# A change to a kernel

A Trainium2 kernel in Tile. Each change is traced through the code before it is run; then its result is given, and at the end why.

## The inputs

From the reference program:

~~~python
kernel_name = 'mk_cond_resid_d1_seqx_r2_324d77'
_drawn_inputs = setup_inputs
def setup_inputs(seed: int=0):
    np.random.seed(seed)
    _w = jnp.asarray
    def _rec_inputs():
        import jax
        import jax.numpy as jnp
        _rk = jax.random.key(seed)
        x = 7.22e-05 + 1 * jax.random.normal(jax.random.fold_in(_rk, 1), (16, 512, 1024), jnp.float32)
        _lenS = 512 - jax.random.randint(jax.random.fold_in(_rk, 7), (16,), 0, max(1, 512 // 4) + 1, jnp.int32)
        _lenS2 = 512 - jax.random.randint(jax.random.fold_in(_rk, 8), (16,), 0, max(1, 512 // 4) + 1, jnp.int32)
        cond_2048 = jax.random.bernoulli(jax.random.fold_in(_rk, 11), 0.5063, (16, 1024)).astype(jnp.float32)
        return (x, cond_2048)
    x, cond_2048 = _rec_inputs()
    def _L0_cond_setup():
        import jax, jax.numpy as jnp
        import numpy as np
        NH = 8
        NEG = -1e+30
        key = jax.random.key(seed)
        k1, k2, k3, k4 = jax.random.split(key, 4)
        B, D, T = (4, 512, 1024)
        x = jax.random.normal(k1, (B, D, T), dtype=jnp.float32)
        mask = jax.random.randint(k2, (B, T), 0, 2).astype(jnp.float32)
        lim = float(np.sqrt(6.0 / (D + D)))
        Wq = jax.random.uniform(k3, (D, D), dtype=jnp.float32, minval=-lim, maxval=lim)
        Wo = jax.random.uniform(k4, (D, D), dtype=jnp.float32, minval=-lim, maxval=lim)
        return {'x': x, 'mask': mask, 'Wq': Wq, 'Wo': Wo}
    _L0_cond_all = _L0_cond_setup()
    _L0_cond_in = {k: v for k, v in _L0_cond_all.items() if k in ('Wq', 'Wo')}
    del _L0_cond_all
    return {'x': x, 'cond_2048': cond_2048, 'L0_cond_Wq': _L0_cond_in['Wq'], 'L0_cond_Wo': _L0_cond_in['Wo']}
def setup_inputs(seed=0):
    import zlib
    import numpy as np
    out = dict(_drawn_inputs(seed))
    spreads = {}
    factors = {}
    for name, (base, spread) in spreads.items():
        noise = np.random.default_rng([zlib.crc32(name.encode()), seed]).standard_normal(out[name].shape)
        drawn = base * np.exp(spread * noise) if base else spread * noise
        out[name] = jnp.asarray(drawn.astype(out[name].dtype))
    for name, factor in factors.items():
        out[name] = (out[name] * factor).astype(out[name].dtype)
    return out
~~~

## The kernel

This version passes the check below. Parts that the changes do not touch are left out, as marked.

~~~python
from contextlib import ExitStack, contextmanager
import numpy as np
import concourse.bacc as bacc
import concourse.bass as bass
import concourse.tile as tile
from concourse import mybir
from concourse.bass_utils import run_bass_kernel_spmd
from concourse.masks import make_identity
F32 = mybir.dt.float32
F32R = mybir.dt.float32r
F16 = mybir.dt.float16
I32 = mybir.dt.int32
AF = mybir.ActivationFunctionType
ALU = mybir.AluOpType
AX = mybir.AxisListType
PS = bass.MemoryType.PSUM
P = 128
D = 512
T = 1024
H = 8
DK = 64
NP = H // 2
DC = D // P
TB = T // P
SCALE = 0.125
# ... lines 26 to 29 left out
HG = H // 2
# ... lines 31 to 38 left out
HPO = 300
FIRST = {544: 40, 528: 54, 512: 0}
class Fast:
    def __init__(self, ctx, tc, x, x_nat, mask_t, wq_t, wo_t, out):
        self.tc, self.nc = tc, tc.nc
        self.x, self.x_nat, self.out = x, x_nat, out
        self.B = B = x.shape[0] // T
        self.wide = [512 if b in (0, B - 2, B - 1) else C if b < 5 else 528 for b in range(B)]
        self.kept = [C if b < B - 2 else 512 for b in range(B)]
        pool = lambda name, bufs, **k: ctx.enter_context(tc.tile_pool(name=name, bufs=bufs, **k))
        self.const = pool("const", 1)
        self.one = pool("one", 1)
        self.dram = pool("dram", 8, space=bass.MemoryType.DRAM)
        self.ps_m = pool("ps_m", 2, space=PS)
# ... lines 53 to 64 stand in the diff
        self.src = {"q": wq_t, "o": wo_t}
        self.setup(mask_t)
    def sb(self, shape, dt, tag, bufs=1):
        return self.one.tile(shape, dt, tag=tag, bufs=bufs, name=tag)
    def pm(self, shape):
        return self.ps_m.tile(shape, F32, tag="m", name="pm")
    def setup(self, mask_t):
        nc, const = self.nc, self.const
        B = self.B
        fixed = self.fixed = lambda name, shape, dt=F32: const.tile(shape, dt, name=name)
        self.mt = fixed("mt", [P, B, TB])
        nc.sync.dma_start(out=self.mt, in_=mask_t)
        self.tri = fixed("tri", [P, P], F16)
# ... lines 78 to 80 left out
        self.on16 = fixed("on16", [P, P], F16)
        nc.vector.memset(self.on16, 1.0)
        def iota(name, shape, pattern, base=0, mult=0, dt=F32):
            t = fixed(name, shape, dt)
# ... lines 85 to 89 left out
        self.kk_kept = fixed("kk_kept", [P, NB - 1])
        for k, first in ((0, P), (4, C)):
            nc.gpsimd.iota(self.kk_kept[:, k:k + 4], pattern=[[P, 4]], base=first, channel_multiplier=0,
# ... lines 93 to 95 left out
        self.ident = fixed("ident", [P, P])
        make_identity(nc, self.ident)
        self.slot5 = iota("slot5", [P, 5], [[P, 5]], 0, 1)
        self.row = iota("row", [P, C - NMIN], [[1, C - NMIN]], NMIN, 0)
        self.n = fixed("n", [P, B])
        self.lo = fixed("lo", [P, B, TB], F16)
        self.oht = fixed("oht", [P, B, TB, NB], F16)
        self.hit = fixed("hit", [P, B, 5])
        self.npad = fixed("npad", [P, B])
        self.ok = fixed("ok", [P, B])
        self.cap = fixed("cap", [P, B])
# ... lines 107 to 110 left out
        self.given16 = fixed("given16", [P, B, TB], F16)
        self.act16 = fixed("act16", [P, B, TB], F16)
        self.rank = fixed("rank", [P, B])
        self.least = fixed("least", [P, 1])
        self.base = fixed("base", [P, B])
        self.first_row = fixed("first_row", [1, B], I32)
        self.qt = fixed("qt", [P, 2, HG, CT])
        self.number = iota("number", [P, B], [[1, B]], 0, 0)
        self.place = iota("place", [P, B], [[1, B]], -1, 0)
# ... lines 120 to 127 stand in the diff
            nc.gpsimd.memset(t[:, :, self.wide[0]:self.wide[0] + 2], 0.0)
        self.rcol = [fixed("rcol%d" % k, [P, P]) for k in range(2)]
# ... lines 130 to 138 stand in the diff
        nc.vector.tensor_reduce(self.low, self.ident.rearrange("p (r k t) -> p k r t", r=HG, k=2)[:, 1], AX.XY, ALU.add)
        self.sign = fixed("sign", [P, 1])
        nc.vector.tensor_scalar(self.sign, self.low, -2.0, 1.0, ALU.mult, ALU.add)
    def load(self, name, c, half=None, after=None):
        if name not in self.w:
            self.w[name] = tuple(self.fixed("w" + name + k, [P, DC, D], F16) for k in "hl")
        cols = slice(0, D) if half is None else slice(half * D // 2, (half + 1) * D // 2)
        raw = self.sb([P, D], F32, *(("xa", 13) if name == "q" else ("xi", 8)))[:, cols]
# ... lines 147 to 156 left out
    def order(self):
        nc, B = self.nc, self.B
        mh = self.given16
        nc.vector.tensor_scalar(mh, self.mt, 0.5, None, ALU.is_gt)
        pn = self.pm([P, B])
        for j in range(TB):
            nc.tensor.matmul(pn, lhsT=self.on16, rhs=mh[:, :, j], start=(j == 0), stop=(j == TB - 1))
        key = self.fixed("key", [P, B])
        nc.vector.scalar_tensor_tensor(key, pn, 32.0, self.number, ALU.mult, ALU.add)
        self.key = key
        nc.vector.tensor_reduce(self.least, key, AX.X, ALU.min)
# ... lines 168 to 170 left out
        with nc.allow_low_precision(reason="one of the terms is 0 or 1, the others are 0"):
            nc.vector.tensor_reduce(self.act16[:, 0], each, AX.X, ALU.add)
    def ranks(self):
        nc, B, key = self.nc, self.B, self.key
        more = self.sb([P, B, B], F16, "c", 4)
        nc.vector.tensor_tensor(more, key.unsqueeze(1).broadcast_to([P, B, B]), key.unsqueeze(2).broadcast_to([P, B, B]), ALU.is_gt)
        nc.vector.tensor_reduce(self.rank, more, AX.X, ALU.add)
    def placed(self, b0, b1):
        B, n = self.B, b1 - b0
# ... lines 180 to 183 left out
    def permute(self, b0, b1):
        nc, B, n = self.nc, self.B, b1 - b0
        at, mh = self.placed(b0, b1), self.given16
        each = self.sb([P, n, TB, B], F16, "hl", 2)
        nc.vector.tensor_tensor(each, at.unsqueeze(2).broadcast_to([P, n, TB, B]),
                                mh.rearrange("p b j -> p j b").unsqueeze(1).broadcast_to([P, n, TB, B]), ALU.mult)
        with nc.allow_low_precision(reason="one of the terms is 0 or 1, the others are 0"):
            nc.vector.tensor_reduce(self.act16[:, b0:b1], each, AX.X, ALU.add)
    def sources(self, b0, b1):
        nc, B, n = self.nc, self.B, b1 - b0
        base = self.base[:, b0:b1]
        who = self.placed(b0, b1)
        nc.vector.tensor_tensor(who, who, self.number.unsqueeze(1).broadcast_to([P, n, B]), ALU.mult)
        nc.vector.tensor_reduce(base, who, AX.X, ALU.add)
        nc.vector.tensor_copy(self.first_row[:, b0:b1], base[0:1, :])
        nc.vector.tensor_scalar(base, base, float(T), None, ALU.mult)
# ... lines 200 to 202 left out
    def slots(self, b0, b1):
        nc = self.nc
        B = b1 - b0
# ... lines 206 to 219 left out
        with self.tc.high_priority(offset=HPO):
            reads = [nc.vector.tensor_copy(n, pn),
# ... lines 222 to 243 left out
    def slots_of(self, b):
        nc = self.nc
        n = self.n[:, b:b + 1]
        mb = self.act16[:, b]
        whole, half = self.sb([P, 8, TB], F32, "c", 4), self.sb([P, TB, 2 * NB], F16, "c", 4)
        free, sign, put, base, slot, hi, far, lo = (whole[:, k] for k in range(8))
        ge, oh = half[:, :, :NB - 1], half[:, :, NB:]
        nc.vector.tensor_scalar(free, mb, -1.0, 1.0, ALU.mult, ALU.add)
        nc.vector.tensor_scalar(sign, mb, 2.0, -1.0, ALU.mult, ALU.add)
        nc.vector.tensor_tensor(put, self.tok, free, ALU.mult)
        pn = self.pm([P, 1])
        for j in range(TB):
            nc.tensor.matmul(pn, lhsT=self.on16, rhs=mb[:, j:j + 1], start=(j == 0), stop=(j == TB - 1))
        pr = self.pm([P, TB])
        nc.tensor.matmul(pr, lhsT=self.tri, rhs=mb, start=True, stop=False)
        for s in range(1, TB):
            self.pe = nc.tensor.matmul(pr[:, s:], lhsT=self.on16, rhs=mb[:, :TB - s], start=False, stop=(s == TB - 1)).ins
        nc.vector.tensor_copy(n, pn)
        nc.vector.scalar_tensor_tensor(base, free, n, put, ALU.mult, ALU.add)
        if b == 0:
            who = self.base[:, 0:1]
            nc.vector.scalar_tensor_tensor(who, n, -32.0, self.least, ALU.mult, ALU.add)
            nc.vector.tensor_copy(self.first_row[:, 0:1], who[0:1, :])
            nc.vector.tensor_scalar(who, who, float(T), None, ALU.mult)
        nc.vector.tensor_tensor(slot, sign, pr, ALU.mult)
        nc.vector.tensor_tensor(slot, slot, base, ALU.add)
        nc.vector.tensor_tensor(ge, slot.unsqueeze(2).broadcast_to([P, TB, NB - 1]),
                                self.kk_kept.unsqueeze(1).broadcast_to([P, TB, NB - 1]), ALU.is_ge)
        nc.vector.scalar_tensor_tensor(far, ge[:, :, 4], float(5 * P - C), slot, ALU.mult, ALU.add)
        nc.vector.tensor_reduce(hi, ge, AX.X, ALU.add)
        nc.vector.scalar_tensor_tensor(lo, hi, -float(P), far, ALU.mult, ALU.add)
        ol = self.st[b]["ol"] = self.sb([P, TB, P], F16, "tmp", 2)
        nc.vector.tensor_tensor(oh, hi.unsqueeze(2).broadcast_to([P, TB, NB]),
                                self.ionb.unsqueeze(1).broadcast_to([P, TB, NB]), ALU.is_equal)
        for j in range(TB):
            nc.vector.tensor_scalar(ol[:, j], self.io128, lo[:, j:j + 1], None, ALU.is_equal)
            if j == 2:
                nc.vector.tensor_tensor(self.oht[:, b], oh, self.tok.unsqueeze(2).broadcast_to([P, TB, NB]), ALU.mult)
# ... lines 282 to 284 left out
    def facts_sums(self, b0, b1):
        nc = self.nc
        B = b1 - b0
# ... lines 288 to 300 left out
        nc.vector.tensor_reduce(e, mb, AX.X, ALU.add)
# ... lines 302 to 304 left out
    def facts_end(self, b0, b1):
        nc = self.nc
        B = b1 - b0
# ... lines 308 to 311 left out
        with self.tc.high_priority(offset=HPO):
            self.seen(nc.vector.tensor_scalar(t, pe, float(T), None, ALU.is_equal))
# ... lines 314 to 320 left out
    def index(self, b):
# ... lines 322 to 330 left out
        self.seen(i)
        i = s["at"] = i.ins
        with self.behind(i):
# ... lines 334 to 339 left out
            A = s["A"] = self.wide[b]
# ... lines 341 to 345 left out
    def behind(self, *ins):
        with ExitStack() as st:
            for i in ins:
                st.enter_context(self.tc.issue_after(i))
            yield
    def once(self, dma, after):
        if after is not None:
            self.tc.add_manual_dep(dma.ins, after.name,
                                   mybir.DependencyInfo(mybir.DependencyClass.Sync, mybir.DependencyReason.DATA),
                                   reason="other transfers come first")
    def warm(self, n):
        t = self.ps_w.tile([P, 4, P], F32, tag="av", name="warm")
        with self.behind(self.pe):
            for _ in range(n):
                i = self.nc.tensor.matmul(t, lhsT=self.on16, rhs=self.on16.unsqueeze(1).broadcast_to([P, 4, P]), start=True, stop=True).ins
        self.pe = i
    def spot(self, n):
        return self.ps[:, 5, :n] if self.spots else self.pm([P, n])
    def spotted(self, i):
# ... lines 365 to 375 stand in the diff
                                   reason="the same banks")
    def other_banks(self, i, *others):
        for o in others:
            self.tc.declare_no_dep(i, o, reason="other banks")
    def post(self, transfer, before=None, urgent=True):
        if self.paced:
# ... lines 382 to 386 left out
    def later(self, f):
        if self.paced:
# ... lines 389 to 391 left out
    def issue(self):
        line = self.urgent or self.spare
        if line:
            before, transfer = line.pop(0)
# ... lines 396 to 401 left out
    def rows(self, idx, tile):
        n = idx.shape[0]
        with self.behind(*self.pool):
            dma = self.nc.gpsimd.indirect_dma_start(out=tile[:n], out_offset=None, in_=self.x,
                                                    in_offset=bass.IndirectOffsetOnAxis(ap=idx, axis=0))
        self.once(dma, self.beat)
# ... lines 408 to 411 left out
    def gather_now(self, b, j):
        s = self.st[b]
        if j < 4:
            s["xa"].append(self.rows(s["idx"][:, j:j + 1], self.sb([P, D], F32, "xa", 13)))
        else:
            s["xt"] = self.rows(s["idx"][:s["A"] - 512, 4:5], self.sb([P, D], F32, "xt"))
    def start(self, b):
        s = self.st[b] = {"xa": [], "xx": [], "v": [], "c": [], "nm": [], "corr": [], "xm": []}
        s["ms2"] = self.sb([P, 2 * DC], F32, "ms2", 4)
    def source(self, b):
        self.st[b]["row"] = self.nc.values_load(self.first_row[0:1, b:b + 1], engines=[mybir.EngineType.SP], min_val=0,
                                                max_val=self.B - 1, skip_runtime_bounds_check_because="a rank's batch is one of all")
    def load_half(self, b, k, after=None):
        c, h = k // 2, k % 2
        if k == 0:
            self.source(b)
        t = self.sb([P, C], F32, "p", 12)[:, :T // 2]
        src = self.x_nat[bass.ds(self.st[b]["row"], 1), c * P:(c + 1) * P, h * T // 2:(h + 1) * T // 2].rearrange("o p t -> (o p) t")
        self.once(self.nc.sync.dma_start(out=t, in_=src), after)
        self.st[b]["xm"].append(t)
    def sum_half(self, b, k):
        s = self.st[b]
        with self.behind(*self.exp):
            self.nc.scalar.activation(s["xm"][k], s["xm"][k], AF.Copy, accum_out=s["ms2"][:, k:k + 1])
    def sum_all(self, b, c, other):
        s = self.st[b]
        if not other:
            return self.sum_half(b, c)
        with self.behind(self.last_hl), self.nc.allow_low_precision(reason="float32"):
            self.nc.vector.tensor_reduce(s["ms2"][:, c:c + 1], s["xm"][c], AX.X, ALU.add)
    def load_all(self, b, c, after=None):
# ... lines 443 to 448 left out
    def xsplit(self, dst, src, scaled=False):
        nc = self.nc
        with self.tc.high_priority(offset=HPO):
# ... lines 452 to 468 left out
        nc, B = self.nc, self.B
# ... lines 470 to 478 left out
    def xt(self, b, k):
        nc, s = self.nc, self.st[b]
        A = s["A"]
        n = P if k < 4 else A - 512
        if n:
            x = s["xa"][k] if k < 4 else s["xt"]
            if b == 0:
                pt = self.ps_0.tile([P, 2, D], F32, tag="s", name="pss")[:, 0, :DC * n].rearrange("p (c n) -> p c n", c=DC)
            else:
                pt = self.pm([P, DC, n])
            for c in range(DC):
                self.pe = nc.tensor.transpose(pt[:, c, :], x[:n, c * P:(c + 1) * P], self.ident[:n, :n]).ins
            self.last_xt = self.pe
            self.xsplit((slice(None), slice(None), slice(k * P, k * P + n)), pt)
            self.last_xs = self.xs
        if k == 4 and b:
            if b == 1 or b > 2 and A < self.wide[b - 1] and b not in self.extra:
                at = A + (b > 1)
                for t in (self.xh, self.xl):
                    nc.gpsimd.memset(t[:, :, at:at + 1], 0.0)
            for o, col in [(o, A + 1) for o in [self.extra.get(b)] if o is not None] + [(b, A)] * (b not in self.extra.values()):
                ms = self.sb([P, DC], F32, "ms", 2)
                m = self.st[o]["ms2"].rearrange("p (c h) -> p c h", h=2)
                if b == 1:
                    nc.vector.tensor_tensor(ms, m[:, :, 0], m[:, :, 1], ALU.add)
                nc.vector.tensor_scalar(ms, ms if b == 1 else self.st[o]["ms2"][:, :DC], SX / T, None, ALU.mult)
                self.xsplit((slice(None), slice(None), col), ms, True)
    def query(self, b, e, g):
        nc, s = self.nc, self.st[b]
        if e == 0 and g == 0:
            s["q"] = self.sb([P, DC, CQ], F32, "q")
        A = s["A"]
        cols = slice(0, A // 2) if g == 0 else slice(A // 2, A + 2)
        pq = self.pm([P, A // 2 + 2])[:, :cols.stop - cols.start]
        wh, wl = self.w["q"]
        k = 0
        for c in range(DC):
            for w, xx in ((wh, self.xh), (wh, self.xl), (wl, self.xh)):
                self.beat = nc.tensor.matmul(pq, lhsT=w[:, c, e * P:(e + 1) * P], rhs=xx[:, c, cols],
                                             start=(k == 0), stop=(k == 3 * DC - 1)).ins
                k += 1
        with self.tc.high_priority(offset=HPO):
            nc.scalar.activation(s["q"][:, e, cols], pq, AF.Copy, scale=1.0 / (SX * SW))
        if g:
            q = s["q"][:, e, NMIN:A]
            nc.vector.tensor_tensor(q, q, s["hr"], ALU.mult)
            if b in self.extra:
                o = self.st[self.extra[b]]
                if e == 0:
                    o["mq"] = self.sb([P, DC], F32, "mq", 5)
                nc.vector.tensor_scalar(o["mq"][:, e:e + 1], s["q"][:, e, A + 1:A + 2], SX, None, ALU.mult)
                o["mqs"] = e + 1
    def qsplit(self, b, e):
        nc, s = self.nc, self.st[b]
        A = s["A"]
        q = s["q"][:, e, :A]
        full = self.sb([P, 3, C], F16, "hl", 2)
        hl = full[:, :, :A]
        nc.vector.tensor_copy(hl[:, 0, :], q)
        nc.vector.tensor_tensor(hl[:, 1, :], q, hl[:, 0, :], ALU.subtract)
        self.last_hl = nc.vector.tensor_copy(hl[:, 2, :], hl[:, 0, :]).ins
        S = C if A > 512 else A
        if A < S:
            nc.vector.tensor_copy(full[:, :, A:], full[:, :, 512:A])
            hl = full
        xx = self.sb([P, 4, C], F16, "xx", 5)[:, :, :S]
        def spread():
            lo, up = slice(0, DK), slice(DK, P)
            nc.sync.dma_start(out=xx[lo, 0:2, :], in_=hl[lo, 0:2, :])
            nc.sync.dma_start(out=xx[up, 0:2, :], in_=hl[lo, 1:3, :])
            nc.sync.dma_start(out=xx[lo, 2:4, :], in_=hl[up, 0:2, :])
            self.last_xx = nc.sync.dma_start(out=xx[up, 2:4, :], in_=hl[up, 1:3, :]).ins
        self.later(spread)
        s["xx"].append(xx)
    def squares(self, v, dst, act=False, first=False):
        nc = self.nc
        sq = self.sb([P, H, DK], F32, "tmp", 2)[:, :v.shape[1]]
        if act:
            i = nc.scalar.activation(sq, v, AF.Square).ins
            if first:
                self.exp = [i]
        else:
            nc.vector.tensor_tensor(sq, v, v, ALU.mult)
        nc.vector.tensor_reduce(dst, sq, AX.X, ALU.add)
    def value(self, b, e):
# ... lines 564 to 570 stand in the diff
            else:
                for h in range(2):
                    nc.tensor.matmul(pv[:, k, h * DK:(h + 1) * DK], lhsT=s["xx"][e][:, 2 * h, k * P:(k + 1) * P],
                                     rhs=self.two, start=True, stop=True)
        v = self.sb([P, 4, P], F32, "v", 6)
        with self.tc.high_priority(offset=HPO):
            nc.scalar.copy(v, pv)
        s["v"].append(v)
        self.squares(v.rearrange("p k (h d) -> p (k h) d", h=2), s["sd"][:, e, :], e < 2 if b == 0 else e == 0, b == 0)
# ... lines 580 to 585 left out
    def value_tail(self, b, g):
# ... lines 587 to 591 left out
        pv = self.pm([P, 2, P])
        for k in range(2):
            nc.tensor.transpose(pv[:, k, :], q[:, k].rearrange("p r t -> p (r t)"), self.ident)
        v = self.sb([P, HG, DK], F32, "tmp", 2)
        split = lambda t: t.rearrange("p (k h) d -> p k h d", h=2)
        nc.vector.tensor_tensor(split(v), pv.rearrange("p k (h d) -> p k h d", h=2),
                                self.par.unsqueeze(1).unsqueeze(3).broadcast_to([P, 2, 2, DK]), ALU.mult)
        self.squares(v, s["sdt"][:, HG * g:HG * g + HG], g == (b > 0), b == 0)
        t = self.sb([P, 2, HG, DK], F32R, "vt", 3)
# ... lines 601 to 607 left out
    def shift(self, b, g):
        self.peaks(b, g)
        self.top(b, g)
        self.bottom(b, g)
    def peaks(self, b, g):
        nc, s = self.nc, self.st[b]
        hs = slice(HG * g, HG * g + HG)
        sm = self.smcol[g][:, :HG]
        nc.vector.tensor_reduce(sm.rearrange("p (e h) -> p e h", h=2),
                                s["sd"][:, 2 * g:2 * g + 2, :].rearrange("p e (k h) -> p e h k", h=2), AX.X, ALU.max)
        if s["A"] > 512:
            nc.vector.tensor_tensor(sm, sm, s["sdt"][:, hs], ALU.max)
    def top(self, b, g):
        nc, s = self.nc, self.st[b]
        pt = self.spot(P)
        self.spotted(nc.tensor.transpose(pt, self.smcol[g], self.ident))
        m = s["m"] = self.sb([P, 1], F32, "m", 2)
        with self.tc.high_priority(offset=HPO):
            self.seen(nc.vector.tensor_reduce(m, pt, AX.X, ALU.max))
    def bottom(self, b, g):
        nc, s = self.nc, self.st[b]
        m = s["m"]
        pb = self.spot(HG)
# ... lines 631 to 637 stand in the diff
        okm = self.sb([P, HG], F32, "okm")
        nc.vector.tensor_scalar(okm, nm[:, :HG], -MMAX, None, ALU.is_ge)
        nc.vector.scalar_tensor_tensor(okm, nm[:, :HG], -MMIN, okm, ALU.is_le, ALU.mult)
        ok1 = self.sb([P, 1], F32, "ok1")
        nc.vector.tensor_reduce(ok1, okm, AX.X, ALU.min)
        nc.vector.tensor_tensor(self.ok[:, b:b + 1], self.ok[:, b:b + 1], ok1, ALU.mult)
        corr = self.sb([P, HG + 1], F32, "corr", 6)
        nc.scalar.activation(corr, nm, AF.Exp)
        nc.vector.tensor_scalar(corr, corr, self.npad[:, b:b + 1], None, ALU.mult)
        s["nm"].append(nm)
        s["corr"].append(corr)
# ... lines 649 to 654 left out
    def tail_scores(self, b, p):
        nc, s = self.nc, self.st[b]
        A = s["A"]
        CH = A // 2
        if True:
            pt = self.ps[:, 0:2]
            for a in range(2):
                for g in range(2):
                    for r in range(HG):
                        xx, k = s["xx"][2 * p + r // 2], r % 2
                        self.beat = nc.tensor.matmul(pt[r * CT:(r + 1) * CT, g, :CH], lhsT=xx[:, 2 * k, 512:C],
                                                     rhs=xx[:, 2 * k + a, g * CH:(g + 1) * CH],
                                                     start=(a == 0), stop=(a == 1)).ins
                        self.other_banks(self.beat, self.left[0], self.left[3])
            t = self.sb([P, C], F32, "p", 12)[:, :A]
            self.left.append(nc.scalar.activation(t.rearrange("p (g c) -> p g c", g=2), pt[:, :, :CH], AF.Exp,
                                                  bias=s["nm"][p][:, HG:], scale=SCALE, accum_out=s["zt"][:, p:p + 1]).ins)
# ... lines 672 to 682 left out
    def scores(self, b, p, u):
        nc, s = self.nc, self.st[b]
        A = s["A"]
# ... lines 686 to 690 left out
        first = FIRST[A]
        places = [(k, 2 * u + i, first + (2 * k + i) * A) for k in range(2) for i in range(2)]
        last = []
        out = self.context_out
# ... lines 695 to 712 left out
        for n, (c0, c1, w, x) in enumerate(calls):
            with self.behind(*last), self.tc.high_priority(offset=HPO if n else 0):
                m = nc.tensor.matmul(flat[:, c0:c1], lhsT=w, rhs=x, start=banks[n] not in banks[:n], stop=banks[n] not in banks[n + 1:])
            if out and banks[n] < 4:
                self.other_banks(m.ins, out)
            elif out and banks[n] not in banks[:n]:
                self.needs(m.ins, out)
            self.other_banks(m.ins, *self.spot_reads)
            if alone and self.left:
                own = (1, 2, 3, 0)[banks[n]]
                if banks[n] not in banks[:n]:
                    self.needs(m.ins, self.left[own])
                self.other_banks(m.ins, *(e for k, e in enumerate(self.left) if k != own))
            elif n == 0 and self.left:
# ... lines 727 to 732 stand in the diff
        ps = {}
        for j in done:
            k, i, at = places[j]
# ... lines 736 to 742 stand in the diff
                self.other_banks(e, *(m for m, bank in zip(mms, banks) if bank != j))
            ps[k, i] = t
        if alone:
            self.left = [self.left[done.index(j)] for j in (3, 0, 1, 2)]
        s.setdefault("p", {}).setdefault(p, {}).update(ps)
    def attend(self, b, p, after=None):
        nc, s = self.nc, self.st[b]
        A = s["A"]
        CH = A // 2
        ps = s["p"].pop(p)
        pav = self.ps[:, 4:6, 240:240 + CH]
        first = []
        exps = self.left if after else []
        for g in (1, 0):
            cols = slice(g * CH, (g + 1) * CH)
            for i in range(3, -1, -1):
                for k in (1, 0):
                    with self.behind(*(first or ([after] if after else []))), self.tc.high_priority(offset=HPO):
                        mm = nc.tensor.matmul(pav[k * DK:(k + 1) * DK, g], lhsT=s["v"][p][:, i, k * DK:(k + 1) * DK],
                                              rhs=ps[k, i][:, cols], start=(i == 3), stop=(i == 0 and A == 512))
                    self.other_banks(mm.ins, *exps[(1 - g) * (self.reach > 512):])
                    if g == 0 and i == 3 and self.reach > 512:
# ... lines 765 to 771 stand in the diff
        nc, s = self.nc, self.st[b]
        A = s["A"]
        CH = A // 2
        for g in (1, 0):
            for k in range(2 if A == C else 1 if A > 512 else 0):
                with self.tc.high_priority(offset=HPO):
                    mm = nc.tensor.matmul(pav[:, g], lhsT=s["vt"][p // 2][:, k, p % 2 * 2:p % 2 * 2 + 2, :],
                                          rhs=s["pt"][:, p % 2, g * CH:(g + 1) * CH], start=False, stop=(k == 1 or A < C))
                self.other_banks(mm.ins, *exps[1 - g:])
        c = self.sb([P, C], F32, "c", 4)
        with self.tc.high_priority(offset=HPO):
            self.context_out = nc.scalar.copy(c[:, :A].rearrange("p (g c) -> p g c", g=2), pav).ins
# ... lines 784 to 787 left out
    def recip_sums(self, b, p):
# ... lines 789 to 796 left out
        for h in range(2 if n else 0):
            q = (2 * p + h) % HG
            rows = slice(q * CT, q * CT + n)
            nc.vector.tensor_tensor(m[:n, h, 4:5], s["zt"][rows, g:g + 1], corr[rows, HG:], ALU.subtract)
# ... lines 801 to 803 left out
    def recip_rows(self, b, p):
        nc, s = self.nc, self.st[b]
        spot = self.spots and p == 3
        pt = self.spot(P) if spot else self.pm([P, P])
        i = nc.tensor.transpose(pt, self.rcol[p % 2], self.ident)
# ... lines 809 to 811 left out
        with self.tc.high_priority(offset=HPO):
            i = nc.vector.tensor_copy(rr, pt[:10])
            self.seen(*[i] * spot)
# ... lines 815 to 817 left out
        A = s["A"]
# ... lines 819 to 823 left out
    def norm_part(self, b, p, cols):
        nc, s = self.nc, self.st[b]
        c = s["c"][p][:, cols]
        self.once(nc.vector.tensor_tensor(c, c, s["rb"][p][:, cols], ALU.mult), self.beat)
# ... lines 828 to 834 left out
    def norm(self, b, p):
# ... lines 836 to 847 left out
        for k, o in enumerate(self.told.get(b, []) if p == NP - 1 else [], len(group) * CT):
# ... lines 849 to 852 left out
        A = s["A"]
# ... lines 854 to 856 left out
        self.once(nc.vector.tensor_tensor(c[:, :A], c[:, :A], s["rb"][p], ALU.mult), self.beat)
# ... lines 858 to 878 left out
    def project(self, b, i, *part):
# ... lines 880 to 882 left out
        with self.tc.high_priority(offset=HPO):
            read = self.plus(x, po)
# ... lines 885 to 893 left out
    def project_tail(self, b, *part):
# ... lines 895 to 897 left out
        told = self.told[b]
# ... lines 899 to 924 left out
    def scatter_now(self, idx, x):
        with self.behind(*(() if self.pool and self.pool[0] in self.scatters else self.pool)):
            dma = self.nc.gpsimd.indirect_dma_start(out=self.out, out_offset=bass.IndirectOffsetOnAxis(ap=idx, axis=0),
                                                    in_=x, in_offset=None)
        self.once(dma, self.beat)
# ... lines 930 to 934 left out
    def last(self, b):
# ... lines 936 to 940 left out
        self.paced = False
        s = self.st[b]
        self.spots = False
        pos = [self.pm([P, D])] + [self.ps[:, k, :] for k in range(3)]
# ... lines 945 to 948 left out
        with self.behind(self.recip):
# ... lines 950 to 957 left out
        self.read = []
# ... lines 959 to 965 left out
    def run(self, flag):
        B = self.B
        L = lambda f, *a: lambda: f(*a)
# ... lines 969 to 972 left out
        def xt(n):
            return [(0.45, L(self.xt, n, c)) for c in range(4)] + [(0.25, L(self.xt, n, 4))]
        def query(n, e, g):
            u = [(1.37, L(self.query, n, e, g))]
            return u + [(0, L(self.qsplit, n, e))] if g else u
        def value(n, e):
            return [(0.45, L(self.value, n, e))]
# ... lines 980 to 985 left out
        self.told = {}
# ... lines 987 to 990 left out
        for i, e in enumerate(ends):
# ... lines 992 to 994 left out
            if e < B - 1:
                tails[e + 1] = e
                past = sum(self.told.values(), [])
                self.told[e] = [o for o in range(B) if o not in past and (o <= e + 1 or o == self.extra.get(e + 1))]
        assert sorted(sum(self.told.values(), [])) == list(range(B)) and sum(rests.values(), []) == list(range(B))
# ... lines 1000 to 1003 left out
        for c in range(DC):
            self.load("q", c, 1)
        halves = [self.split("q", c, h) for h in range(2) for c in range(DC)]
        wide = []
# ... lines 1008 to 1042 stand in the diff
        def wide_rest(c):
            with self.behind(self.last_hl):
                wide[c]()
# ... lines 1046 to 1084 stand in the diff
                free, sums, rows, third, tail, rest = {}, [], [], [], [], []
                if b:
                    sums, rows, third = [(0, L(self.recip_sums, o, 3))], [(0.1, L(self.recip_rows, o, 3))], [(0, L(self.norm, o, 3))]
                if n < B:
                    if b in tails:
                        free[0] = [L(self.late, o, 4)]
                        tail = [(2.6, L(self.project_tail, o))] + [(0, L(self.spread, x)) for x in rests[b] if x in self.told[o]]
                    for x in rests.get(b, []):
                        free.setdefault(0, []).extend(L(self.late, x, j) for j in range(5, 9))
                        rest += [(0, L(self.rest, x, j)) for j in range(5, 9)]
                    early = [(0, L(self.spread, x)) for x in rests.get(b, []) if b not in tails or x not in self.told[o]]
# ... lines 1096 to 1098 left out
                pk, tp, bt = ((lambda o, g, f=f, c=c: [(c, L(f, o, g))]) for f, c in ((self.peaks, 0), (self.top, 0.1), (self.bottom, 0.1)))
                new = [g for g in groups if b == g[0] - 2], [g for g in groups if b == g[0] - 1]
                turn = [(0.1, L(self.recip_rows, b, 1))]
                if n < B:
                    q, x, v = (lambda e, g: query(n, e, g)), xt(n), (lambda e: [(0.25, L(self.value, n, e))])
# ... lines 1104 to 1110 left out
                    if b:
                        pre = [(0, L(f, *g)) for g in new[0] for f in (self.permute, self.active)]
                        post = [(0.3, L(self.slots, *g)) for g in new[0]] + [(0, L(self.facts_sums, *g)) for g in new[1]]
                        end = [(0.1, L(self.facts_end, *g)) for g in new[1]]
                        plan = {(0, 0): sums + x[:2], (0, 1): x[2:4],
                                (3, 0): rows + x[4:] + q(0, 0) + second, (3, 1): pre + q(0, 1) + carry, (4, 0): value(b, 3),
# ... lines 1117 to 1120 left out
                                (14, 1): rest + pk(n, 0), (16, 0): P_(2) + take[3:], (16, 1): q(3, 0) + tp(n, 0) + q(3, 1),
                                (17, 0): bt(n, 0) + v(2) + tc(1) + [(0, L(self.means, n))]}
                        carry = P_(3)
                    else:
# ... lines 1125 to 1131 stand in the diff
                                (11, 0): hot + q(1, 1) + turn,
                                (12, 0): tc(0) + v(0) + rng[:2] + q(2, 0), (13, 0): index + q(2, 1),
                                (14, 0): tv(0) + rng[2:] + take[:3], (14, 1): v(1) + pk(n, 0),
                                (16, 0): q(3, 0) + tp(n, 0) + q(3, 1) + take[3:], (16, 1): bt(n, 0),
                                (17, 0): v(2) + tc(1) + [(0, L(self.means, n))]}
                else:
# ... lines 1138 to 1140 left out
                    free[0] = come[0]
                    for c, l in zip(come[1:] + [[]], leave):
                        free[0] += c + l
                    plan = {(0, 0): sums + [(0, L(self.spread, x)) for x in rests[b]], (1, 1): second, (3, 0): rows + carry + value(b, 3) + pk(b, 1),
                            (7, 0): third + tp(b, 1) + P_(0) + bt(b, 1), (11, 0): P_(1), (13, 0): P_(2), (14, 1): [(0, self.ranges)],
                            (16, 1): P_(3)}
                if b in (1, 2):
                    plan[12, 1] += [(0, L(range_w, " oq"[b], c)) for c in range(DC)]
                if b == 0:
                    for c in range(DC):
                        free.setdefault(3 * c + 3, []).append(lambda c=c: self.load("o", c, None, self.beat))
                        free.setdefault((9, 10, 16, 17)[c], []).append(L(wide_high, c))
                if b == 1:
                    for c in range(DC):
                        free.setdefault(c, []).append(L(wide_rest, c))
# ... lines 1156 to 1158 left out
                for k, x in enumerate([x for x in (b + 2, self.extra.get(b + 2)) if x is not None and x < B]):
# ... lines 1160 to 1163 left out
                    for c in range(DC):
                        at = 3 * c + k + (0 if b else 4)
                        free.setdefault(at, []).append(L(self.load_all, x, c) if b else lambda x=x, c=c: self.load_all(x, c, self.beat))
                        free.setdefault(at + (2 if b + 2 in self.extra else 4), []).append(L(self.sum_all, x, c, b == 0 and x == 1))
                def fill(st, half):
                    for _, f in plan.get((st, half), []):
                        f()
                for st, (p, i) in enumerate(S):
                    soon, self.soon = self.soon, []
                    for f in soon + free.get(st, []):
# ... lines 1174 to 1177 left out
                    if i == 0:
                        for f in todo:
                            f(self.last_xt if p == 0 and b + 1 < B else self.beat)
# ... lines 1181 to 1185 left out
                    for _ in range(1 + (i in (0, 2, 3)) if b < B - 2 else -(-len(self.urgent + self.spare) // (N - st))):
                        self.issue()
                    fill(st, 1)
                    if i == 3:
                        todo.append(lambda after=None, b=b, p=p: self.attend(b, p, after))
                        if p < 3:
                            free.setdefault(st + 1, []).append(L(self.recip_sums, b, p))
                            if p != 1 or n == B:
                                free.setdefault(st + 2, []).append(L(self.recip_rows, b, p))
                            if p < 2:
                                free.setdefault(min(st + 8, N - 1), []).append(L(self.norm, b, p))
                self.st.pop(b - 4, None)
            stack.close()
        bad = self.const.tile([1, 1], F32, name="bad")
        self.nc.vector.tensor_reduce(bad, self.ok[0:1, :], AX.X, ALU.add)
        self.nc.vector.tensor_scalar(flag, bad, -1.0, float(B), ALU.mult, ALU.add)
def general_batch(tc, pools, consts, b, x, mask, out):
    nc = tc.nc
    big, wrk, small, ps_s, ps_t, ps_o = pools
    ident, wq, wo = consts
    bs = bass.ds(b, 1)
    xt = big.tile([P, TB, D], F32, name="g_xt")
    nc.sync.dma_start(out=xt, in_=x[bs].rearrange("o (j p) d -> p (o j) d", p=P))
    cm = big.tile([P, T], F32, name="g_cm")
# ... lines 1210 to 1213 left out
    neg = big.tile([P, T], F32, name="g_neg")
    nc.vector.tensor_scalar(neg, cm, -1.0, -NEG, ALU.add, ALU.mult)
    xT = big.tile([P, DC, T], F32, name="g_xT")
# ... lines 1217 to 1279 left out
def general(tc, x, mask, wq_t, wo_t, out, B):
# ... lines 1281 to 1283 left out
    with ExitStack() as c:
# ... lines 1285 to 1288 left out
        ident = k.tile([P, P], F32, name="g_ident")
# ... lines 1290 to 1296 left out
def attention_kernel(tc, x, x_nat, mask_t, mask, wq_t, wo_t, out):
    nc = tc.nc
    B = x.shape[0] // T
    with tc.tile_pool(name="flag", bufs=1) as fp:
# ... lines 1301 to 1305 left out
        with tc.If(bad > 0):
            first = nc.vector.memset(flag, 0)
            for i in fast.scatters:
                tc.add_manual_dep(first.ins, i.name, mybir.DependencyInfo(mybir.DependencyClass.Sync, mybir.DependencyReason.DATA),
# ... lines 1310 to 1312 left out
    B = x.shape[0]
# ... lines 1314 to 1329 left out
    B, d, t = x.shape
    return np.ascontiguousarray(np.transpose(r.results[0]["y_out"].reshape(B, t, d), (0, 2, 1)))
~~~

## The check

Each version is built for the chip and then run in the instruction-level simulator with its race detector on. The run must end, and the outputs must be finite and agree with the reference within bounds. A version can fail by a data race, a semaphore race, a deadlock, NaN or inf, wrong values, a read of memory that it has not written, or a refusal by the build. The simulator fills memory that was never written with NaN and refuses most reads of bytes that still belong to an earlier tile. Tile gives a tile its slot at its first write; tiles of one tag take their slots in the order in which the code first writes them, while other ready work may be reordered; a deadlock over slots is found when the kernel is built.

## Change 1, to the kernel above

~~~diff
--- before.py
+++ after.py
@@ -53,12 +53,12 @@
         self.begun = ExitStack()
         self.ps_0 = self.begun.enter_context(tc.tile_pool(name="ps_0", bufs=2, space=PS))
         self.ps_w = self.begun.enter_context(tc.tile_pool(name="ps_w", bufs=1, space=PS))
-        self.context_out, self.left, self.read, self.spots, self.spot_reads = None, [], [], False, []
+        self.context_out, self.left, self.read, self.spots, self.spot_reads, self.free_reads = None, [], [], False, [], []
         self.main = lambda: pool("ps_s", 1, space=PS).tile([P, 6, 512], F32, tag="s", name="pss")
         self.st = {}
         self.scatters = []
         self.exp, self.pool = [], []
-        self.paced, self.beat = False, None
+        self.paced, self.beat, self.between = False, None, {}
         self.urgent, self.spare = [], []
         self.soon = []
         self.w, self.raw = {}, {}
@@ -120,8 +120,6 @@
         nc.gpsimd.memset(self.place[:, 0:1], float(B - 1))
     def setup2(self):
         nc, fixed = self.nc, self.fixed
-        self.quad = fixed("quad", [P, HG])
-        nc.vector.tensor_reduce(self.quad, self.ident.rearrange("p (r t) -> p r t", r=HG), AX.X, ALU.add)
         self.xh = fixed("xh", [P, DC, CQ], F16)
         self.xl = fixed("xl", [P, DC, CQ], F16)
         for t in (self.xh, self.xl):
@@ -130,9 +128,13 @@
         self.smcol = [fixed("smcol%d" % k, [P, P]) for k in range(2)]
         for t in self.rcol + self.smcol:
             nc.gpsimd.memset(t, 0.0)
+        self.big = fixed("big", [P, self.B + 2 * DC])
+    def setup3(self):
+        nc, fixed = self.nc, self.fixed
+        self.quad = fixed("quad", [P, HG])
+        nc.vector.tensor_reduce(self.quad, self.ident.rearrange("p (r t) -> p r t", r=HG), AX.X, ALU.add)
         self.two = fixed("two", [P, DK], F16)
         nc.vector.tensor_tensor(self.two, self.ident[:, :DK], self.ident[:, DK:], ALU.add)
-        self.big = fixed("big", [P, self.B + 2 * DC])
         self.par = fixed("par", [P, 2])
         nc.vector.tensor_tensor(self.par, self.quad[:, 0:2], self.quad[:, 2:4], ALU.add)
         self.low = fixed("low", [P, 1])
@@ -365,11 +367,12 @@
         if self.spots:
             self.other_banks(i.ins, *self.left)
         return i
-    def seen(self, *reads):
+    def seen(self, *reads, free=True):
         if self.spots:
             for i in reads:
                 self.other_banks(i.ins, *self.left)
                 self.spot_reads.append(i.ins)
+                self.free_reads += [i.ins] * free
     def needs(self, i, *others):
         for o in others:
             self.tc.add_manual_dep(i, o.name, mybir.DependencyInfo(mybir.DependencyClass.Sync, mybir.DependencyReason.DATA),
@@ -564,7 +567,7 @@
         nc, s = self.nc, self.st[b]
         if e == 0:
             s["sd"] = self.sb([P, DC, H], F32, "sd")
-        pv = self.pm([P, 4, P])
+        pv = self.pm([P, 4, P]) if b or e > 1 else self.ps_0.tile([P, 2, D], F32, tag="s", name="pss")[:, 0].rearrange("p (k n) -> p k n", k=4)
         for k in range(4):
             if b == 0:
                 nc.tensor.transpose(pv[:, k, :], s["q"][:, e, k * P:(k + 1) * P], self.ident)
@@ -631,7 +634,7 @@
         s["at"] = self.spotted(nc.tensor.matmul(pb, lhsT=m.broadcast_to([P, P]), rhs=self.ident[:, :HG], start=True, stop=True)).ins
         nm = self.sb([P, HG + 1], F32, "nm", 4)
         with self.tc.high_priority(offset=HPO):
-            self.seen(nc.vector.tensor_scalar(nm[:, :HG], pb, -SCALE, None, ALU.mult))
+            self.seen(nc.vector.tensor_scalar(nm[:, :HG], pb, -SCALE, None, ALU.mult), free=False)
         t = self.sb([P, HG], F32, "nq", 2)
         nc.vector.tensor_tensor(t, nm[:, :HG], self.quad, ALU.mult)
         s["top"] = nc.vector.tensor_reduce(nm[:, HG:], t, AX.X, ALU.add).ins
@@ -727,6 +730,8 @@
                 self.needs(m.ins, *self.left)
             last = [m.ins]
             mms.append(m.ins)
+            if n in self.between:
+                self.between.pop(n)()
         self.beat = last[0]
         self.left, self.context_out, self.reach = [], None, A
         done = sorted(range(4), key=lambda j: len(banks) - banks[::-1].index(j)) if alone else (3, 0, 1, 2)
@@ -736,7 +741,7 @@
             t = self.sb([P, C], F32, "p", 12)[:, :A]
             e = nc.scalar.activation(t, flat[:, at:at + A], AF.Exp, bias=s["nm"][p // 2][:, p % 2 * 2 + k:p % 2 * 2 + k + 1],
                                      scale=SCALE, accum_out=s["z"][:, 2 * p + k, i:i + 1]).ins
-            self.other_banks(e, *self.spot_reads)
+            self.other_banks(e, *self.free_reads)
             self.exp = [e]
             self.left.append(e)
             if alone:
@@ -765,7 +770,7 @@
                         self.needs(mm.ins, *exps[:1])
                     first = first or [mm.ins]
         self.pend = b, p, pav, exps
-        self.spot_reads = []
+        self.spot_reads, self.free_reads = [], []
     def attend_tail(self):
         b, p, pav, exps = self.pend
         exps = exps and self.left
@@ -1008,35 +1013,41 @@
         def wide_high(c):
             with self.behind(*self.exp):
                 wide.append(self.split("o", c))
+        stack = ExitStack()
+        stack.enter_context(self.tc.manual_schedule(engines={mybir.EngineType.PE}))
         with self.tc.high_priority(offset=HPO):
             self.order()
             self.slots_of(0)
-        self.warm(5)
+        self.warm(7)
         self.index(0)
         for j in range(4):
             self.gather(0, j)
-        self.warm(13)
         with self.behind(self.st[0]["at"], self.pe):
             for f in halves:
                 f()
-            self.ranks()
-            self.permute(1, 2)
+            with self.tc.high_priority(offset=HPO):
+                self.ranks()
+                self.permute(1, 2)
             self.setup2()
         for i in range(DC):
             self.load_half(0, i)
-        for k in range(3):
-            with self.behind(self.pe):
-                self.xt(0, k)
-            self.warm(2)
-            if k == 2:
-                for i in range(DC, 2 * DC):
-                    self.load_half(0, i, self.pe)
-        def slots1():
-            with self.behind(self.pe):
-                self.sources(1, 2)
-                self.slots_of(1)
+        self.warm(12)
+        sums0 = [(0, L(self.sum_half, 0, k)) for k in range(2 * DC)]
+        for _, f in sums0[:4]:
+            f()
+        self.xt(0, 0)
+        with self.tc.high_priority(offset=HPO):
+            self.slots_of(1)
+        self.setup3()
+        self.warm(1)
+        self.xt(0, 1)
+        self.warm(2)
+        self.xt(0, 2)
+        for i in range(DC, 2 * DC):
+            self.load_half(0, i, self.pe)
         def index1():
             with self.behind(self.last_xs):
+                self.sources(1, 2)
                 self.index(1)
                 self.facts_sums(0, 2)
         g1 = [(0, L(self.gather, 1, j)) for j in range(5)]
@@ -1046,39 +1057,36 @@
         def range_w(name, c):
             with self.behind(self.last_hl):
                 self.range_w(name, c)
-        def shift0():
-            with self.tc.high_priority(offset=HPO):
-                self.shift(0, 0)
-        first = query(0, 0, 0) + xt(0)[3:] + [(0, slots1)] + query(0, 1, 0) + query(0, 0, 1)
-        sums0 = [(0, L(self.sum_half, 0, k)) for k in range(2 * DC)]
-        split1 = query(0, 1, 1)[1:]
-        first += sums0[:4] + value(0, 0) + query(0, 1, 1)[:1] + [(0, index1)]
-        first += value(0, 1) + split1 + sums0[4:] + query(0, 2, 0) + g1[:2] + query(0, 2, 1)[:1]
+        first = query(0, 0, 0) + xt(0)[3:] + query(0, 1, 0) + [(0, index1)] + query(0, 0, 1) + sums0[4:5]
+        first += query(0, 1, 1) + value(0, 0) + value(0, 1) + sums0[5:] + query(0, 2, 0) + query(0, 2, 1)[:1] + g1
         first += [(0, L(self.sources, 2, B))]
-        first += [(0, shift0)]
         for _, f in first:
             f()
-        with self.behind(self.st[0]["top"]):
-            for _, f in query(0, 2, 1)[1:]:
-                f()
-        first_top = self.st[0]["top"]
         self.begun.close()
         self.ps = self.main()
+        def largest():
+            with self.tc.high_priority(offset=HPO):
+                self.peaks(0, 0)
+                self.top(0, 0)
+        def told():
+            with self.tc.high_priority(offset=HPO):
+                self.bottom(0, 0)
+            with self.behind(self.st[0]["top"]):
+                self.qsplit(0, 2)
+        self.between = {1: largest, 5: told}
         def apart(f, *a):
             def run():
-                with self.behind(first_top):
+                with self.behind(self.st[0]["top"]):
                     f(*a)
             return run
         self.paced = True
         groups = [(2, 4), (4, 8), (8, 11), (11, B - 2), (B - 2, B)]
         todo, carry = [], []
         if True:
-            stack = ExitStack()
             for b in range(B + 1):
                 o, n = b - 1, b + 1
                 if b == 0:
                     self.spots = True
-                    stack.enter_context(self.tc.manual_schedule(engines={mybir.EngineType.PE}))
                 if b == B:
                     self.last(o)
                     break
@@ -1125,7 +1133,7 @@
                         pre = [(0, L(f, *g)) for g in new[0] for f in (self.permute, self.active)]
                         post = [(0.3, L(self.slots, *g)) for g in new[0]]
                         rng0 = [(0, apart(self.range_x, 0, c)) for c in range(DC)]
-                        plan = {(0, 0): g1[2:] + query(0, 3, 0) + value(0, 2) + rng0,
+                        plan = {(0, 0): query(0, 3, 0) + value(0, 2) + rng0,
                                 (3, 0): query(0, 3, 1) + [(0.1, L(self.facts_end, 0, 2))] + x[:1] + value(0, 3) + pk(b, 1),
                                 (5, 0): x[1:4], (5, 1): x[4:],
                                 (7, 0): pre + tp(b, 1) + q(0, 0) + bt(b, 1) + q(0, 1), (8, 1): q(1, 0) + post,
~~~

### Trace

1. The hunks, in order.
- `__init__`: adds the list `free_reads` and the dict `between`.
- `setup2`/`setup3`: `quad`, `two`, `par`, `low`, `sign` move to `setup3`; `big` stays.
- `seen`: records a read in `free_reads` unless `free=False`.
- `value`: for b = 0, e = 0, 1, `pv` comes from `ps_0`, tag "s", `[P, 2, D]`, bank 0 viewed as 4 × 128.
- `bottom`: the read of `pb` gets `free=False`.
- `scores`: calls `between[n]` inside the matmul loop; the Exp now drops dependencies against `free_reads` instead of `spot_reads`.
- `attend`: clears `free_reads`.
- `run`: PE `manual_schedule` starts before `order`; warm counts change; `sums0[:4]`, `slots_of(1)`, `setup3`, `sources(1, 2)`, `g1` move.
- `shift0` is replaced by `largest` (n = 1) and `told` (n = 5), both traced after `self.ps = self.main()` with `spots` true.
- The plan loses `g1[2:]`.

2. Constants from `setup3`. It is traced after `xt(0, 0)` and `slots_of(1)`. Those read `ident`, `on16`, `tri`, `tok`, `kk_kept`, `ionb`, `io128`, none from `setup3`. `quad` is first read in `bottom`, `two` in `value` for b > 0, `par` in `value_tail`. All come later in the trace, so each has its writer first.

3. `slots_of(1)` ahead of `sources(1, 2)`. Does it need `self.base`? Its `base` is `whole[:, 3]`, a local; `self.base` is touched only under `if b == 0`. It reads `act16[:, 1]`, written by `permute(1, 2)` earlier. In `index1`, `sources(1, 2)` stands before `index(1)`. `ol` (tag "tmp", 2 slots): batch 0's is consumed by `index(0)`, batch 1's by `index1`, and the first `squares` tile ("tmp") comes in `value(0, 0)`, after `index1`. The slots suffice.

4. Tags of the prologue. "p" (12): eight halves of batch 0, all summed by `sums0` inside `first`. "xa" (13): four raw Wq tiles, four for batch 0, four for batch 1 make 12 on the printed lines. "hl" (2): `qsplit(0, 0)`, `qsplit(0, 1)`, released by `spread`, unpaced at that point. `ms2` of batch 0 is read in `xt` only under `k == 4 and b`, after all eight sums.

5. New `pv`. `[:, 0]` is 512 fp32, one bank; four transposes of 128 columns fill it, and `scalar.copy` reads all of it. `wide[0]` = 512, so A = 512; `q[:, 0, 0:512]` is written by `query(0, 0, 0)` and `query(0, 0, 1)` before `value(0, 0)`, likewise e = 1. PSUM: `ps_m` 2 + `ps_0` 2 × 2 + `ps_w` 1 = 7 banks, unchanged. Tag "s" rotates over xt 0 to 3, then the two `pv`, each released by a reader traced right behind. `begun.close()` follows both. Nothing open here.

6. First `scores(0, 0, u)`. A = 512, `FIRST[512]` = 0, `at` = 0, 512, 1024, 1536: banks 0 to 3 of `self.ps`. The spot is `self.ps[:, 5, :n]`, a different bank of the same tile. The construction of `calls` is left out (lines 695 to 712); two passes over four places would give n = 0 to 7, so n = 1 and n = 5 would both fire. Before the Exp loop `s["nm"][0]` then exists, appended by `bottom`.

7. `largest` at n = 1. `peaks` reads `sd[:, 0:2]`, written by `value(0, 0)` and `value(0, 1)`. The transpose T writes `ps[:, 5, :128]`; `left` is empty, so `spotted` drops nothing. The VectorE reduce R1 reads `pt` after T (read after write). R1 enters `spot_reads` and `free_reads`. The Trainium skill, "PSUM — Partial Sum Buffer", states that a first matmul clears the bits of its own bank only, so T in bank 5 leaves the open groups in banks 0 to 3 intact. Matmuls n = 2 to 5 drop their edge to R1 through `other_banks(m.ins, *self.spot_reads)`; they write banks 0 to 3 while R1 reads bank 5, which that page counts as clean.

8. `told` at n = 5. The matmul B writes `ps[:, 5, :4]` with `lhsT=m`, so it waits for R1 through `m`; that also orders R1's read of bank 5 before B's write. R2 (`tensor_scalar` into `nm[:, :HG]`) reads `pb` after B. Matmuls n = 6, 7 drop their edge to R2 and touch banks 0 to 3 only. On the fixed PE queue the order is M0, M1, T, M2 to M5, B, M6, M7. T waits for VectorE work that depends on earlier PE instructions only; B likewise. Any same-tile edge from R1 to M0, M1 points backward. No cycle appears.

9. The Exps of that call. Each reads one of banks 0 to 3 and takes `bias` from `nm[:, 0..1]`, written by R2. Had the declaration against R2 stayed, that read-after-write edge would have been dropped. With `free=False` R2 is absent from `free_reads`, so the edge stands. The declaration against R1 drops no data edge: the Exp does not read `m`, and R2 follows B, which follows R1. The `alone` line drops Exp edges to `mms` of other banks only; T and B are not in `mms`.

10. `seen` in `bottom` for later batches still calls `other_banks(i.ins, *self.left)`, which separates R2 from earlier Exps. R2 writes a fresh `nm` tile ("nm", 4 slots), two per batch, so the slot it takes was last read two batches earlier. Keeping R2 out of `free_reads` only adds edges, from later Exps back to an earlier R2. Does such an edge deadlock? R2 depends on B, traced earlier on PE than the scores matmuls that Exp awaits. It does not.

11. Later users of bank 5. `attend(0, 0)` writes `ps[:, 4:6, 240:496]`. Its declarations name only `exps`, so the edges to R1 and R2 in bank 5 remain with Tile. `facts_end(0, 2)` at plan step (3, 0) uses code left out; its `seen` call is unchanged. `spot_reads` holding R1 and R2 also frees later scores matmuls, which for batch 0 stay within banks 0 to 3.

12. `qsplit(0, 2)` now runs with `paced` true, so `spread` goes through `later`; the paced branch is left out (lines 389 to 391). `xx[2]` is read by scores for p = 2; `value(0, 2)` takes the b == 0 transpose path from `q`. `qsplit(0, 3)` in the plan already takes the paced route and its consumer is p = 3. `apart` looks up `st[0]["top"]` at run time: step (0, 0), after the first `scores` if line 1174 to 1185 order holds; those lines are left out. `ok[:, 0]` is updated by `bottom` now later than `facts_sums(0, 2)` and still before `facts_end`, the earlier relative order.

13. PE order in the prologue under `manual_schedule`. `order`, `slots_of(0)`, warm, `index(0)`, warm, `xt(0, 0)`, `slots_of(1)`, further xt, queries. Tag "m" (2 slots): `slots_of` holds `pn` and `pr` together, both read by VectorE right after; `xt` for b = 0 uses `ps_0`. Each PE instruction waits only for earlier-traced work, and `warm` uses `behind(self.pe)`, again backward. `xsplit` writes `xh`, `xl` after `setup2`. `load_half(0, i)` needs `first_row[0]` from `slots_of(0)`. The fixed order follows the trace and closes no loop.

14. Weighing. No printed line shows a certain fault. The riskiest new access is the first Exp's bias read of `nm[:, :HG]`, produced inside the scores loop through bank 5 of the same PSUM tile; `free=False` together with `self.other_banks(e, *self.free_reads)` keeps that edge. Remaining risks, in order: a race around bank 5 through the dropped edges in left-out lines, then a slot deadlock under the longer fixed PE order. The forecast is a pass.

Verdict before the run: it passes the check (chance of passing: 71 in 100).

### Result

The version passed the check.

## Why change 1 passed

A near version read memory that it had not written, or went out of bounds:

~~~text
RuntimeError: Attempt to read data for sbuf tensor nm_620 (id: 112) accessed memory that's uninitialized
~~~

From that version to this one:

~~~diff
--- before.py
+++ after.py
@@ -54,5 +54,5 @@
         self.ps_0 = self.begun.enter_context(tc.tile_pool(name="ps_0", bufs=2, space=PS))
         self.ps_w = self.begun.enter_context(tc.tile_pool(name="ps_w", bufs=1, space=PS))
-        self.context_out, self.left, self.read, self.spots, self.spot_reads = None, [], [], False, []
+        self.context_out, self.left, self.read, self.spots, self.spot_reads, self.free_reads = None, [], [], False, [], []
         self.main = lambda: pool("ps_s", 1, space=PS).tile([P, 6, 512], F32, tag="s", name="pss")
         self.st = {}
@@ -368,9 +368,10 @@
             self.other_banks(i.ins, *self.left)
         return i
-    def seen(self, *reads):
+    def seen(self, *reads, free=True):
         if self.spots:
             for i in reads:
                 self.other_banks(i.ins, *self.left)
                 self.spot_reads.append(i.ins)
+                self.free_reads += [i.ins] * free
     def needs(self, i, *others):
         for o in others:
@@ -634,5 +635,5 @@
         nm = self.sb([P, HG + 1], F32, "nm", 4)
         with self.tc.high_priority(offset=HPO):
-            self.seen(nc.vector.tensor_scalar(nm[:, :HG], pb, -SCALE, None, ALU.mult))
+            self.seen(nc.vector.tensor_scalar(nm[:, :HG], pb, -SCALE, None, ALU.mult), free=False)
         t = self.sb([P, HG], F32, "nq", 2)
         nc.vector.tensor_tensor(t, nm[:, :HG], self.quad, ALU.mult)
@@ -741,5 +742,5 @@
             e = nc.scalar.activation(t, flat[:, at:at + A], AF.Exp, bias=s["nm"][p // 2][:, p % 2 * 2 + k:p % 2 * 2 + k + 1],
                                      scale=SCALE, accum_out=s["z"][:, 2 * p + k, i:i + 1]).ins
-            self.other_banks(e, *self.spot_reads)
+            self.other_banks(e, *self.free_reads)
             self.exp = [e]
             self.left.append(e)
@@ -770,5 +771,5 @@
                     first = first or [mm.ins]
         self.pend = b, p, pav, exps
-        self.spot_reads = []
+        self.spot_reads, self.free_reads = [], []
     def attend_tail(self):
         b, p, pav, exps = self.pend
@@ -1057,6 +1058,6 @@
             with self.behind(self.last_hl):
                 self.range_w(name, c)
-        first = query(0, 0, 0) + xt(0)[3:] + query(0, 1, 0) + [(0, index1)] + sums0[4:6] + query(0, 0, 1)
-        first += query(0, 1, 1) + sums0[6:] + value(0, 0) + value(0, 1) + query(0, 2, 0) + query(0, 2, 1)[:1] + g1
+        first = query(0, 0, 0) + xt(0)[3:] + query(0, 1, 0) + [(0, index1)] + query(0, 0, 1) + sums0[4:5]
+        first += query(0, 1, 1) + value(0, 0) + value(0, 1) + sums0[5:] + query(0, 2, 0) + query(0, 2, 1)[:1] + g1
         first += [(0, L(self.sources, 2, B))]
         for _, f in first:
~~~

The weakest place is the first `scores` call. `self.between = {1: largest, 5: told}` traces `bottom(0, 0)` inside the matmul loop with `spots` true. The VectorE `tensor_scalar(nm[:, :HG], pb, -SCALE, ...)` reads PSUM bank 5, and it also writes the SBUF tile `nm`, from which the Exps of that call take `bias` (columns 0 and 1 for p = 0).

The rule comes from the code and the message: `declare_no_dep` names a pair of instructions, not a buffer. A declaration meant for "other banks" therefore also removes the read-after-write edge on `nm`.

In the near version `seen` put that instruction into `spot_reads`, and `self.other_banks(e, *self.spot_reads)` freed each Exp from it. The message reports an uninitialized read of `nm_620` without naming the reader; among the lines that differ, only the Exp's declaration takes the edge to that write from a reader of `nm`. The other difference, the places of `sums0` in `first`, does not touch `nm`.

Here `free=False` keeps the writer out of `free_reads`, and the Exp uses `self.other_banks(e, *self.free_reads)`, so the edge stays. The scores matmuls, which do not read `nm`, remain free of it.

In the kernel before the change, `shift0` ran before `self.spots = True`, so `seen` recorded nothing for this write. For later groups, the deciding order is left out. The chip was not run.

The trace in hindsight. Step 9 decided it: `free=False` keeps the edge from the writer of `nm` to the Exp's bias, and the near version's message fits that.

Step 2 is false in "`quad` is first read in `bottom`": `setup3` reads it first, to form `par`, after its write, so nothing changes.

Step 4's count of 12 "xa" tiles rested on left-out lines: `halves` splits eight Wq halves, so eight raw tiles are likely. Step 4 is also false in that all of `sums0` runs inside `first`: `sums0[:4]` runs before it, ahead of `xt(0, 0)`, and only the last four run inside it. Its list of "hl" tiles leaves out `each` of `permute(1, 2)`. Neither changes the outcome. Steps 3, 6, 8, 11 and 12 also rested on left-out code or the guessed eight calls.

The result settles, for the simulator, the doubts over a bank 5 race, a slot deadlock under the fixed PE order, the paced `qsplit(0, 2)` and the lookup in `apart`.

To carry over. When a change moves an instruction to where it joins a list used for `declare_no_dep`, list everything that instruction writes, not only the PSUM bank it reads. Check that no instruction freed from it reads that output, a bias operand included.
